# A change to a kernel

A Trainium2 kernel in raw Bass. Each change is traced through the code before it is run; then its result is given, and at the end why.

## The inputs

From the reference program:

~~~python
kernel_name = 'mk_decoder_postln_d1_seqx_r8_1fca56'
~~~

The reference program's inputs, by name, type and shape:

~~~text
x: float32 [32, 64, 512]
ctx_4096: float32 [32, 64, 512]
L0_attn_freqs_cos: float32 [1, 64]
L0_attn_freqs_sin: float32 [1, 64]
L0_attn_wq: float32 [4096, 512]
L0_attn_wk: float32 [1024, 512]
L0_attn_wv: float32 [1024, 512]
L0_attn_wo: float32 [512, 4096]
L0_attn_k_cache: float32 [128, 32, 8, 128]
L0_attn_v_cache: float32 [128, 32, 8, 128]
L0_attn_block_idx: int32 [16]
L0_xattn_Wq: float32 [512, 4096]
L0_xattn_bq: float32 [4096]
L0_xattn_Wkv: float32 [512, 2048]
L0_xattn_bkv: float32 [2048]
L0_xattn_Wo: float32 [4096, 512]
L0_xattn_bo: float32 [512]
L0_ffn_W: float32 [512, 512]
L0_ffn_b: float32 [512]
L0_ffn_A: float32 [8, 512, 16]
L0_ffn_B: float32 [8, 16, 512]
L0_ffn_p_scores: float32 [8]
~~~

## The kernel

This version passes the check below. Parts that the changes do not touch are left out, as marked.

~~~python
import concourse.bass as bass
from concourse import mybir
from contextlib import ExitStack
F32 = mybir.dt.float32
F32R = mybir.dt.float32r
I32 = mybir.dt.int32
U32 = mybir.dt.uint32
ALU = mybir.AluOpType
ACT = mybir.ActivationFunctionType
AX = mybir.AxisListType
D = 512
T = 2048
NT = T // 128
NC = D // 128
NH = 32
G = 8
HD = 128
KEYS = 576
HALF = KEYS // 2
SCALE = float(HD) ** -0.5
LN_EPS = 1e-5
E_R = 128
class Count:
    def __init__(self, h):
        self.h, self.n = h, 0
class Queue:
    def __init__(self):
        self.ops, self.seen = [], {}
    def wait(self, *tokens):
        for t in tokens:
            if t is None:
                continue
            if isinstance(t, list):
                self.wait(*t)
                continue
            c, v = t
            if self.seen.get(id(c), 0) < v:
                self.seen[id(c)] = v
                self.ops.append(lambda e, h=c.h, v=v: e.wait_ge(h, v))
    def do(self, fn, count=None, by=1):
        if count is None:
            self.ops.append(fn)
            return None
        self.ops.append(lambda e: fn(e).then_inc(count.h, by))
        count.n += by
        return (count, count.n)
    def run(self, e):
        for op in self.ops:
            op(e)
def decoder_kernel(nc, x, ctx_in, fcos, fsin, wq, wk, wv, wo, k_cache, v_cache, block_idx,
                   xWq, xbq, xWkv, xbkv, xWo, xbo, fW, fb, fA, fB, fp, out):
    with ExitStack() as top:
        pe, dve, act, pool, sp = Queue(), Queue(), Queue(), Queue(), Queue()
        def sem(name):
            return Count(top.enter_context(nc.semaphore(name)))
        def sb(name, shape, dt=F32, scope=top):
            return scope.enter_context(nc.sbuf_tensor(name, shape, dt))
        def pair(name, shape, scope=top):
            return sb(name + "h", shape, F32R, scope), sb(name + "l", shape, F32R, scope)
        def f(ap):
            return ap.bitcast(F32)
# ... lines 62 to 64 left out
        bank = [top.enter_context(nc.psum_tensor(f"bank{i}", [128, 512], F32)) for i in range(2)]
        big = [top.enter_context(nc.psum_tensor(f"big{i}", [128, 2, 512], F32)) for i in range(3)]
# ... lines 67 to 86 left out
        c_kv = sem("c_kv")
# ... lines 88 to 107 left out
        c_add = sem("c_add")
        c_ln = sem("c_ln")
        c_lna = sem("c_lna")
        c_bo = sem("c_bo")
# ... lines 112 to 115 left out
        c_ffa = sem("c_ffa")
        c_ffd = sem("c_ffd")
        c_out = sem("c_out")
        ident = sb("ident", [128, 128])
        xacc = sb("xacc", [128, NT, D])
# ... lines 121 to 125 left out
        xTh, xTl = pair("xT", [128, NC, T])
        wqh, wql = pair("wqT", [128, 4, NC, 128])
        wkvh, wkvl = pair("wkvT", [128, NC, 128])
        raw = sb("raw", [128, 3, 512])
        t_id0 = pool.do(lambda e: e.memset(ident[:, :], 0.0), c_init)
        pool.wait(t_id0)
        t_id = pool.do(lambda e: e.affine_select(
            out=ident[:, :], in_=ident[:, :], compare_op=ALU.not_equal, fill=1.0, base=0,
            pattern=[[-1, 128]], channel_multiplier=1), c_init)
        t_x = []
        def load_x(q):
            w = 1 if q == 0 else 4
            for a in range(4 * q, 4 * q + 4, w):
                t = sp.do(lambda e, a=a: e.dma_start(
                    xacc[:, a:a + w, :], xf[128 * a:128 * a + 128 * w, :].rearrange("(t p) d -> p t d", p=128)),
                    c_x[a if q == 0 else q + 3], 16)
                t_x.extend([t] * w)
        def products(dst, terms, count, first=True, final=True):
            tok = None
            for i, (a, b) in enumerate(terms):
                end = i == len(terms) - 1
                tok = pe.do(lambda e, a=a, b=b, s=first and i == 0, z=final and end:
                            e.matmul(dst, a, b, start=s, stop=z), count if end else None)
            return tok
        def split3(ah, al, bh, bl):
            return [(ah, bh), (ah, bl), (al, bh)]
        def transposes(dst, srcs, count):
            tok = None
            for i, s in enumerate(srcs):
                tok = pe.do(lambda e, i=i, s=s: e.transpose(dst[:, 128 * i:128 * i + 128], s, ident[:, :]),
                            count if i == len(srcs) - 1 else None)
            return tok
        def hi_lo(src, hi, lo, t_src, t_free, c_hi, c_lo):
            act.wait(t_src, t_free)
            a = act.do(lambda e: e.activation(hi, src, ACT.Copy), c_hi)
            dve.wait(a)
            return dve.do(lambda e: e.tensor_tensor(lo, src, f(hi), ALU.subtract), c_lo)
        t_stat = {}
        def ln_stats(tiles, t_in):
            a, b = tiles[0], tiles[-1] + 1
            dve.wait(t_in)
            for tt in tiles:
                t = dve.do(lambda e, tt=tt: e.bn_stats(stat[:, tt, :], xacc[:, tt, :]), c_ln)
            dve.wait(t)
            for tt in tiles:
                t = dve.do(lambda e, tt=tt: e.bn_aggr(mv[:, tt, :], stat[:, tt, :]), c_ln)
            dve.wait(t)
            t = dve.do(lambda e: e.tensor_scalar(mv[:, a:b, 1], mv[:, a:b, 1], LN_EPS, None, ALU.add), c_ln)
            for tt in tiles:
                t_stat[tt] = t
        t_rstd = {}
        def ln_root(tiles):
            a, b = tiles[0], tiles[-1] + 1
            act.wait([t_stat[t] for t in tiles])
            t = act.do(lambda e: e.activation(rstd[:, a:b], mv[:, a:b, 1], ACT.Sqrt), c_lna)
            for tt in tiles:
                t_rstd[tt] = t
        def ln_rows(tiles):
            a, b = tiles[0], tiles[-1] + 1
            dve.wait([t_rstd[t] for t in tiles])
            t = dve.do(lambda e: e.reciprocal(rstd[:, a:b], rstd[:, a:b]), c_ln)
            dve.wait(t)
            for tt in tiles:
                t = dve.do(lambda e, tt=tt: e.tensor_scalar(
                    xacc[:, tt, :], xacc[:, tt, :], mv[:, tt, 0:1], rstd[:, tt:tt + 1],
                    ALU.subtract, ALU.mult), c_ln)
            return t
        one = ExitStack()
# ... lines 194 to 198 left out
        v4a, v4b = sb("v4a", [128, 2, 128], F32R, one), sb("v4b", [128, 2, 128], F32R, one)
        vtmp = sb("vtmp", [64, 128], F32R, one)
        P = sb("P", [128, 8, KEYS + 64], F32, one)
        pth, ptl = pair("pt", [128, 2, 512], one)
        qTh, qTl = pair("qT", [128, 2, 512], one)
        oh, ol = pair("oT", [128, 3, 512], one)
        cosb = sb("cosb", [128, 64], F32, one)
        sinb = sb("sinb", [128, 64], F32, one)
        ccol = sb("ccol", [128, 2], F32, one)
        cs2 = sb("cs2", [128, 1], F32, one)
        bidx = sb("bidx", [128, 4], I32, one)
        prow = sb("prow", [128, 1], I32, one)
        prowf = sb("prowf", [128, 1], F32, one)
        idx0 = sb("idx0", [128, 4], F32, one)
        idx = sb("idx", [128, G, 4], I32, one)
        nmx = sb("nmx", [128, 8], F32, one)
        rsum = sb("rsum", [128, 8], F32, one)
        rrec = sb("rrec", [128, 8], F32, one)
        load_x(0)
        bi = block_idx.rearrange("(k a) -> a k", a=4)
        for a in range(4):
            t_c = sp.do(lambda e, a=a: e.dma_start(
                bidx[32 * a:32 * a + 32, :], bi[a:a + 1, :].to_broadcast([32, 4]), allow_slow_non_contiguous=True), c_cst, 16)
        sp.do(lambda e: e.dma_start(cosb[:, :], fcos.to_broadcast([128, 64])), c_cst, 16)
        sp.do(lambda e: e.dma_start(sinb[:, :], fsin.to_broadcast([128, 64])), c_cst, 16)
        for i, v in enumerate((fcos, fsin)):
            t_c = sp.do(lambda e, i=i, v=v: e.dma_start(
                ccol[:, i:i + 1], v.rearrange("a (d o) -> (a d) o", o=1).unsqueeze(1).to_broadcast([64, 2, 1]),
                allow_slow_non_contiguous=True),
                c_cst, 16)
        t_row = t_id
        for a in range(4):
            pool.wait(t_row)
            t_row = pool.do(lambda e, a=a: e.iota(prow[32 * a:32 * a + 32, :], [[0, 1]], base=0,
                                                  channel_multiplier=8), c_init)
        def constants():
            dve.wait(t_c, t_row)
            t = dve.do(lambda e: e.tensor_copy(prowf[:, :], prow[:, :]), c_kvd)
            dve.wait(t)
            t = dve.do(lambda e: e.tensor_scalar(idx0[:, :], bidx[:, :], 256.0, prowf[:, 0:1], ALU.mult, ALU.add), c_kvd)
            dve.wait(t)
            for g in range(G):
                t_idx = dve.do(lambda e, g=g: e.tensor_scalar(idx[:, g, :], idx0[:, :], float(g), None, ALU.add), c_kvd)
            t = dve.do(lambda e: e.tensor_scalar(cosb[:, :], cosb[:, :], SCALE, None, ALU.mult), c_kvd)
            t = dve.do(lambda e: e.tensor_scalar(sinb[:, :], sinb[:, :], SCALE, None, ALU.mult), c_kvd)
            t = dve.do(lambda e: e.tensor_tensor(ccol[:, :], ccol[:, :], ccol[:, :], ALU.mult), c_kvd)
            dve.wait(t)
            t = dve.do(lambda e: e.tensor_tensor(cs2[:, :], ccol[:, 0:1], ccol[:, 1:2], ALU.add), c_kvd)
            dve.wait(t)
            t_rot = dve.do(lambda e: e.tensor_scalar(cs2[:, :], cs2[:, :], SCALE, None, ALU.mult), c_kvd)
            return t_idx, t_rot
        t_v4 = t_row
        for b in range(2):
            pool.wait(t_v4)
            t_v4 = pool.do(lambda e, b=b: e.memset(f(v4b[64:128, b, :]), 0.0), c_init)
        kc_v = k_cache.rearrange("n b h d -> (n b h) d")
# ... lines 255 to 265 left out
        def raw_slot():
            s = raw_n[0] % len(raws)
            raw_n[0] += 1
            sp.wait(raw_free[s])
            return s
        def load_raw(dst_view, src):
            s = raw_slot()
            return s, sp.do(lambda e: e.dma_start(dst_view(raws[s]), src), c_raw[s], 16)
        def load_bias():
            s = raw_slot()
            sp.do(lambda e: e.dma_start(raws[s][0:32, 0:128], xbq.rearrange("(h d) -> h d", d=128)), c_raw[s], 16)
            return s, sp.do(lambda e: e.dma_start(raws[s][32:48, 0:128], xbkv.rearrange("(h d) -> h d", d=128)),
                            c_raw[s], 16)
        def as_rows(r):
            return r
        def as_blocks(r):
            return r.rearrange("p (o d) -> p o d", d=128)
        m_free = [None]
        pt_free, pt_n = [None, None], [0]
        def pt_bank():
            b = pt_n[0] % 2
            pt_n[0] += 1
            pe.wait(pt_free[b])
            return b, ps_pt[b][:, :]
        def weight(loaded, hi, lo, t_free):
            s, t_in = loaded
            b, ps = pt_bank()
            pe.wait(t_in, t_id)
            t = transposes(ps, [raws[s][:, 128 * c:128 * c + 128] for c in range(4)], c_wtr)
            raw_free[s] = t
            pt_free[b] = hi_lo(ps, hi, lo, t, t_free, c_whi, c_wlo)
            return pt_free[b]
        def split_weight(key, loaded, hi, lo, t_free, by_chunk=False, low=None):
            s, t_in = loaded
            blk = raws[s].rearrange("p (c d) -> p c d", d=128) if by_chunk else raws[s]
            act.wait(t_in, t_free)
            a = act.do(lambda e: e.activation(hi, blk, ACT.Copy), c_whi)
            eng, count = low or (pool, c_wlp)
            eng.wait(a)
            t_w[key] = raw_free[s] = eng.do(lambda e: e.tensor_tensor(lo, blk, f(hi), ALU.subtract), count)
        def token_tile(ps, t_bank_free, srcs, t_in, col, t_free):
            pe.wait(t_in, t_id, t_bank_free)
            t = transposes(ps, srcs, c_xtr)
            lo = hi_lo(ps.rearrange("p (c t) -> p c t", c=NC), xTh[:, :, col:col + 128],
                       xTl[:, :, col:col + 128], t, t_free, c_xhi, c_xlo)
            return t, lo
        CT = 1024
        t_w, w_done = {}, {}
        t_ct = [None] * NT
# ... lines 315 to 319 left out
        def flat(ap):
            return ap.rearrange("p c d -> p (c d)")
        def gather(g, what, dst, src, count, t_free):
            pool.wait(t_idx, t_free)
            for b in range(4):
                t = pool.do(lambda e, b=b: e.indirect_dma_start(
                    dst[:, b, :], None, src, bass.IndirectOffsetOnAxis(ap=idx[:, g, b:b + 1].bitcast(U32), axis=0)),
                    count, 16)
            state[what] = t
        def task(kind, n):
            if kind == "wq":
                return ("wq", n, lambda: load_raw(as_rows, wq_v[n]))
            if kind == "wo":
                return ("wo", n, lambda: load_raw(as_blocks, wo_v[n]))
            if kind == "wk":
                return ("wk", n, lambda: load_raw(as_rows, wk_v[n]))
            if kind == "wv":
                return ("wv", n, lambda: load_raw(as_rows, wv_v[n]))
            if kind == "xwq":
                return (kind, n, lambda: load_raw(as_blocks, wq2_v[n]))
            if kind == "xwk":
                return (kind, n, lambda: load_raw(as_blocks, wkv2_v[n]))
            if kind == "ctx":
                return (kind, n, lambda: load_raw(as_rows, cf[128 * n:128 * n + 128, :]))
            if kind == "bias":
                return (kind, n, load_bias)
            return (kind, n, lambda: None)
        def run_task(kind, n, loaded):
            if kind == "wq":
                t_wq[n] = weight(loaded, flat(wqh[:, n % 4]), flat(wql[:, n % 4]), wq_done.get(n - 4))
# ... lines 350 to 383 left out
            elif kind == "kn":
                b = n % 2
                w, ps = pt_bank()
                pe.wait(state["wk"], t_xT[0])
                terms = []
                for c in range(NC):
# ... lines 390 to 416 left out
            elif kind == "vs":
                b = n % 2
                act.wait(state["gv"], v_done.get(n - 2))
                a = act.do(lambda e: e.activation(vh[:, b], rkv[:, :, :], ACT.Copy), c_kva)
                pool.wait(a)
                t = pool.do(lambda e: e.tensor_tensor(vl[:, b], rkv[:, :, :], f(vh[:, b]), ALU.subtract), c_kvp)
                state["rkv_done"] = t
                t_v[n] = [t]
            elif kind == "xwq":
                split_weight(("wq", n), loaded, flat(wqh[:, n % 4]), flat(wql[:, n % 4]), wq_done[NH - 4 + n % 4])
            elif kind == "xwk":
                split_weight(("wk", n), loaded, flat(wkvh[:, :, :]), flat(wkvl[:, :, :]), state["wkv_done"])
            elif kind == "ctx":
                s, t_in = loaded
                w, ps = pt_bank()
                raw_free[s], t_ct[n] = token_tile(ps, None, [raws[s][:, 128 * c:128 * c + 128] for c in range(NC)],
                                                  t_in, CT + 128 * n, t_qp[125])
                pt_free[w] = t_ct[n]
            elif kind == "bias":
                s, t_in = loaded
                w, ps = pt_bank()
                pe.wait(t_in, t_id)
                raw_free[s] = t = pe.do(lambda e: e.transpose(ps[:, 0:48], raws[s][0:48, 0:128], ident[0:48, 0:48]),
                                        c_xtr)
                dve.wait(t)
                state["bqk"] = pt_free[w] = dve.do(lambda e: e.tensor_copy(bqk[:, :], ps[:, 0:48]), c_kvd)
            elif kind == "xt":
                w, ps = pt_bank()
                _, t_xT[n // 4] = token_tile(ps, None, [xacc[:, n, 128 * c:128 * c + 128] for c in range(NC)],
                                             t_x[n], 128 * n, None)
                pt_free[w] = t_xT[n // 4]
            elif kind == "stats":
                ts = list(range(2 * n, 2 * n + 2))
                ln_stats(ts, [t_addx[t] for t in ts])
        pre = [task(*a)[2]() for a in (("wq", 0), ("wq", 1), ("wk", 0))]
        for q in range(1, 4):
            load_x(q)
        banks = [ps_o, big[0][:, 0, :], big[0][:, 1, :], big[1][:, 0, :], big[1][:, 1, :]]
        bank_free, turn = [None] * 5, [0]
        def x_tiles(q):
            for tt in range(4 * q, 4 * q + 4):
                b = turn[0] % 5
                turn[0] += 1
                _, t_xT[q] = token_tile(banks[b], bank_free[b], [xacc[:, tt, 128 * c:128 * c + 128] for c in range(NC)],
                                        t_x[tt], 128 * tt, None)
                bank_free[b] = t_xT[q]
        x_tiles(0)
        t_idx, t_rot = constants()
        run_task("gk", 0, None)
        run_task("wq", 0, pre[0])
        run_task("wq", 1, pre[1])
        x_tiles(1)
        run_task("wk", 0, pre[2])
        plan = {}
        for g in range(G):
            s = 16 * g
            plan[s] = [("wo", 4 * g)]
            plan[s + 1] = [("wo", 4 * g + 1)]
            plan[s + 2] = [("wq", 4 * g + 2)]
            plan[s + 3] = [("wq", 4 * g + 3)]
            plan[s + 8] = [("wo", 4 * g + 2)]
            plan[s + 9] = [("wo", 4 * g + 3)]
            if g + 1 < G:
                plan[s + 4] = [("gk", g + 1), ("wk", g + 1)]
                plan[s + 5] = [("rot", g + 1), ("kn", g + 1), ("gv", g + 1)]
                plan[s + 6] = [("kT", g + 1)]
                plan[s + 7] = [("vs", g + 1)]
                plan[s + 10] = [("wv", g + 1)]
                plan[s + 11] = [("vn", g + 1)]
                plan[s + 12] = [("wq", 4 * g + 4)]
                plan[s + 13] = [("wq", 4 * g + 5)]
        for n, a in ((-1, ("xt", 12)), (-1, ("xt", 13)), (-1, ("xt", 14)), (-1, ("xt", 15)), (-1, ("vs", 0)),
                     (117, ("xwk", 0)), (118, ("xwq", 0)), (119, ("xwq", 1)), (122, ("bias", 0)),
                     (123, ("ctx", 0)), (124, ("ctx", 1)),
                     (125, ("xwq", 2)), (126, ("xwq", 3)),
                     (127, ("ctx", 2)), (128, ("ctx", 3))):
            plan.setdefault(n, []).append(a)
        order = [(s, a) for s in sorted(plan) for a in plan[s]]
        queue = [(s, task(*a)) for s, a in order]
        pending = {}
        nxt = [0]
        def prefetch(upto):
            while nxt[0] < len(queue) and queue[nxt[0]][0] <= upto:
                s, (kind, n, load) = queue[nxt[0]]
                pending[(kind, n)] = load()
                nxt[0] += 1
        UNITS = 128
        t_qp, t_q, t_s, t_max, t_exp, t_rec, t_p = {}, {}, {}, {}, {}, {}, {}
        t_phi, t_bank = {}, {}
        t_tr, t_plo, t_pv, t_olo, t_wod = {}, {}, {}, {}, {}
        t_addx = [None] * NT
        t_wop = {}
        def head(u):
            return 2 * (u // 8) + u % 2
        def qg(u):
            return (u % 8) // 2
        def q_pe(u, a=0, z=12):
            h, c0 = head(u), 512 * qg(u)
            pe.wait(t_wq[h], t_xT[qg(u)], m_free[0])
            terms = []
            for c in range(NC):
                terms += split3(wqh[:, h % 4, c, :], wql[:, h % 4, c, :],
                                xTh[:, c, c0:c0 + 512], xTl[:, c, c0:c0 + 512])
            t = products(ps_m, terms[a:z], c_q if z == 12 else None, first=a == 0, final=z == 12)
            if z == 12:
                wq_done[h] = t_qp[u] = t
        def q_out(u):
            t_q[u] = hi_lo(ps_m, qTh[:, u % 2], qTl[:, u % 2], t_qp[u], t_s.get(4 * (u - 2) + 3), c_qhi, c_qlo)
            m_free[0] = t_q[u]
        def s_pe(u, t):
            i, b = 4 * u + t, (head(u) // 4) % 2
            pe.wait(t_q[u], t_kT[head(u) // 4], t_kn[head(u) // 4], t_exp.get(i - 2))
            a, z = 128 * t, 128 * t + 128
            dst = ps_s[i % 2]
# ... lines 531 to 539 left out
        def s_max(u, t):
            i = 4 * u + t
            dve.wait(t_s[i])
            t_max[i] = dve.do(lambda e: e.tensor_reduce(
                nmx[:, i % 8:i % 8 + 1], ps_s[i % 2][:, :, 0:HALF], AX.XY, ALU.max, negate=True), c_max)
        def s_exp(u, t):
            i = 4 * u + t
            act.wait(t_max[i], t_tr.get(5 * (u - 2) + 4))
            t_exp[i] = act.do(lambda e: e.activation(
                P[:, i % 8, 0:KEYS].rearrange("p (k n) -> p k n", k=2), ps_s[i % 2][:, :, 0:HALF], ACT.Exp,
                bias=nmx[:, i % 8:i % 8 + 1], scale=1.0, accum_out=rsum[:, i % 8:i % 8 + 1]), c_exp)
        def s_norm(u, t):
            i = 4 * u + t
            dve.wait(t_exp[i])
            dve.do(lambda e: e.tensor_copy(P[:, i % 8, KEYS:KEYS + 64], P[:, i % 8, 512:KEYS]), c_dup)
            t_rec[i] = dve.do(lambda e: e.reciprocal(rrec[:, i % 8:i % 8 + 1], rsum[:, i % 8:i % 8 + 1]), c_rec)
            pool.wait((c_dup, c_dup.n), t_rec[i])
            t_p[i] = pool.do(lambda e: e.tensor_scalar(
                P[:, i % 8, :], P[:, i % 8, :], rrec[:, i % 8:i % 8 + 1], 1.0, ALU.mult, ALU.mult), c_p)
        def tr_pe(u, j):
            k = 5 * u + j
            b, ps = pt_bank()
            t_bank[k] = b
            for t in range(4):
                src = P[:, (4 * u + t) % 8, 128 * j:128 * j + 128]
                pe.wait(t_p[4 * u + t])
                t_tr[k] = pe.do(lambda e, t=t, src=src: e.transpose(ps[:, 128 * t:128 * t + 128], src, ident[:, :]),
                                c_tr if t == 3 else None)
        def tr_hi(u, j):
            k = 5 * u + j
            act.wait(t_tr[k], t_pv.get(k - 2))
            t_phi[k] = act.do(lambda e: e.activation(pth[:, k % 2], ps_pt[t_bank[k]][:, :], ACT.Copy), c_phi)
        def tr_lo(u, j):
            k = 5 * u + j
            dve.wait(t_phi[k])
            t_plo[k] = pt_free[t_bank[k]] = dve.do(lambda e: e.tensor_tensor(
                ptl[:, k % 2], ps_pt[t_bank[k]][:, :], f(pth[:, k % 2]), ALU.subtract), c_plo)
# ... lines 577 to 589 left out
        def o_out(u):
            t_olo[u] = hi_lo(ps_o, oh[:, u % 3], ol[:, u % 3], t_pv[5 * u + 4], t_wod.get(u - 3), c_ohi, c_olo)
        def m_bank(u, t):
            return ps_s[0][:, 0, :] if u == UNITS - 1 and t % 2 else ps_m
        def wo_pe(u, t):
            a, z, tt = 128 * t, 128 * t + 128, 4 * qg(u) + t
            pe.wait(t_olo[u], t_wo[head(u - 1)], t_wo[head(u)], m_free[0] if m_bank(u, t) is ps_m else t_exp[4 * u + 3],
                    t_addx[tt - 2] if u == UNITS - 1 and t >= 2 else None)
            terms = []
            for w in (u - 1, u):
                h = head(w)
                terms += split3(oh[:, w % 3, a:z], ol[:, w % 3, a:z], woh[:, h % 3], wol[:, h % 3])
            tok = products(m_bank(u, t), terms, c_wo)
            for w in (u - 1, u):
                t_wod[w] = tok
                wo_done[head(w)] = tok
            t_wop[tt] = tok
        def wo_add(u, t):
            tt = 4 * qg(u) + t
            dve.wait(t_wop[tt], t_addx[tt])
            t_addx[tt] = dve.do(lambda e: e.tensor_tensor(
                xacc[:, tt, :], m_bank(u, t), xacc[:, tt, :], ALU.add), c_add)
            if m_bank(u, t) is ps_m:
                m_free[0] = t_addx[tt]
        def wo_steps(u):
            w, half = (u - 1, 0) if u % 2 == 0 else (u - 2, 1)
            return [(w, 2 * half), (w, 2 * half + 1)] if 1 <= w < UNITS else []
        def real(u):
            return 0 <= u < UNITS
        q_pe(0)
        q_out(0)
        run_task("kn", 0, None)
        run_task("rot", 0, None)
        q_pe(1)
        run_task("kT", 0, None)
        run_task("gv", 0, None)
        run_task("wv", 0, task("wv", 0)[2]())
        x_tiles(2)
        run_task("vn", 0, None)
        pe.wait(bank_free)
        prefetch(1)
        on_pe = ("wq", "wo", "wk", "wv", "kn", "vn", "kT", "ctx", "xt")
        for u in range(-1, UNITS + 2):
            nxt_, cur, todo = real(u + 1), real(u), wo_steps(u)
            prefetch(u + 2)
            def new(fn, t):
                if nxt_:
                    fn(u + 1, t)
            def old(fn, j):
                if cur:
                    fn(u, j)
            def wo_do(fn, i):
                if todo:
                    fn(*todo[i])
            new(s_pe, 0)
            if real(u + 2):
                q_out(u + 2)
            old(tr_hi, 1)
            new(s_max, 0)
            old(tr_lo, 1)
            new(s_exp, 0)
            old(pv_pe, 0)
            wo_do(wo_pe, 0)
            new(s_norm, 0)
            old(tr_pe, 2)
            wo_do(wo_add, 0)
            new(s_pe, 1)
            old(tr_hi, 2)
            new(s_max, 1)
            old(tr_lo, 2)
            new(s_exp, 1)
            old(pv_pe, 1)
            old(tr_pe, 3)
# ... lines 663 to 699 left out
        def barrier(engines):
            toks = [(c, c.n) for c in counts if c.n]
            for e in engines:
                e.wait(toks)
# ... lines 704 to 709 left out
        HT = NT // 2
# ... lines 711 to 729 left out
        GG = 2 * G
        STEPS = 4 * GG
        def blocks_at(g, s):
            if s == 0:
                return [("wo", 4 * g + j) for j in range(4)]
            if g == GG - 1:
                return {1: [("fw", 0), ("fw", 1)], 2: [("fw", 2), ("fw", 3), ("fa", 0), ("fb", 0)]}.get(s, [])
            if s == 1:
                a = [("wk", g + 2)] if g + 2 < GG else []
                return a + ([("wv", g + 2), ("wv", g + 3)] if g % 2 == 0 and g + 2 < GG else [])
            if s == 2:
                return [("wq", 4 * (g + 1) + j) for j in range(4)]
            return []
        def tiles_at(g, s):
            return [HT + 2 * s, HT + 2 * s + 1] if g == G - 1 else []
        line = [("wv", 0), ("wv", 1)] + [("ctx", t) for t in range(4, HT)] + [("wk", 1)]
        for n in range(STEPS):
            line += [("ctx", t) for t in tiles_at(n // 4, n % 4)] + blocks_at(n // 4, n % 4)
# ... lines 748 to 765 left out
        def ahead(upto):
            while at[0] < min(len(line), upto):
                fetched[line[at[0]]] = load2(*line[at[0]])
                at[0] += 1
        def take(kind, n):
            assert line[at[1]] == (kind, n), (line[at[1]], kind, n)
            ahead(at[1] + len(raws))
            at[1] += 1
            return fetched.pop((kind, n))
        def load_fa():
            r = raw_slot()
            for c in range(NC):
                t = sp.do(lambda e, c=c: e.dma_start(
                    raws[r][:, 128 * c:128 * c + 128].rearrange("p (x r) -> p x r", r=16),
                    fA[:, 128 * c:128 * c + 128, :].rearrange("x p r -> p x r")), c_raw[r], 16)
            return r, t
        def wk_at(g):
            return (wkh2[:, :], wkl2[:, :]) if g % 2 else (flat(wkvh[:, :, :]), flat(wkvl[:, :, :]))
        FA = CT + 512
# ... lines 785 to 812 left out
        q_banks = ps_q + [ps_tp, ps_w, ps_sc[:, 0, :], ps_sc[:, 1, :]] + ps_ov
        ov_free = [None, None]
        def q_bank():
            b = q_turn[0] % q_ring[0]
            q_turn[0] += 1
            pe.wait(q_free[b])
            return b, q_banks[b]
        def tile_bank(tt, over):
            if over:
                pe.wait(ov_free[tt % 2])
                return ov_free, tt % 2, ps_ov[tt % 2]
            b, ps = q_bank()
            return q_free, b, ps
        t_x2 = [None] * NT
        x2_done, ct_done = [None] * 4, [None] * 4
        def ctx_tile(tt, over=False):
            s, t_in = take("ctx", tt)
            i = tt % HT
            free, b, ps = tile_bank(tt, over)
            raw_free[s], t_ct[tt] = token_tile(ps, None, [raws[s][:, 128 * c:128 * c + 128] for c in range(NC)], t_in,
                                               CT + 128 * i, ct_done[i // 2])
            free[b] = t_ct[tt]
        def x2_tile(tt, t_in, over=False):
            i = tt % HT
            free, b, ps = tile_bank(tt, over)
            t, t_x2[tt] = token_tile(ps, None, [xacc[:, tt, 128 * c:128 * c + 128] for c in range(NC)], t_in,
                                     128 * i, x2_done[i // 2])
            free[b] = t_x2[tt]
            pool.wait(t, t_bob)
            t_addx[tt] = pool.do(lambda e: e.tensor_tensor(xacc[:, tt, :], xacc[:, tt, :], bob[:, :], ALU.add), c_bo)
        t_x3, t_x3t, t_l3 = [None] * NT, [None] * NT, [None] * NT
        def normal3(tiles):
            ln_stats(tiles, [t_addx[t] for t in tiles])
            ln_root(tiles)
            t = ln_rows(tiles)
            for tt in tiles:
                t_l3[tt] = t
        def x3_tile(tt, t_free, over=False):
            free, b, ps = tile_bank(tt, over)
            t_x3t[tt], t_x3[tt] = token_tile(ps, None, [xacc[:, tt, 128 * c:128 * c + 128] for c in range(NC)],
                                             t_l3[tt], 128 * (tt % 8), t_free)
            free[b] = t_x3[tt]
        def rows2(g, s):
            return [HT * (g // G) + 2 * s, HT * (g // G) + 2 * s + 1]
        t_q2, t_k2, t_v2, t_s2, t_p2, t_pt2, t_pv2, t_o2 = {}, {}, {}, {}, {}, {}, {}, {}
        t_wo2, t_tr2 = {}, {}
        w_free = [None]
        def qproj(n, p):
            g, s = n // 4, n % 4
            c0 = 256 * s
            b, ps = q_bank()
            pe.wait([t_x2[t] for t in rows2(g, s)])
            for j in range(2):
                h = 4 * g + 2 * p + j
                pe.wait(t_w[("wq", h)])
                terms = []
                for c in range(NC):
                    terms += split3(wqh[:, h % 4, c], wql[:, h % 4, c], xTh[:, c, c0:c0 + 256], xTl[:, c, c0:c0 + 256])
                t = products(ps[:, 256 * j:256 * j + 256], terms, c_q)
                w_done[("wq", h)] = t
            x2_done[s] = t
            views = []
            act.wait(t, t_s2.get(n - 1), t_bqk)
            for j in range(2):
                h = (4 * g + 2 * p + j) % NH
                hi, lo = q2h[:, :, p, 64 * j:64 * j + 64], q2l[:, :, p, 64 * j:64 * j + 64]
                src = ps[:, 256 * j:256 * j + 256].rearrange("p (b i) -> p b i", i=64)
                views.append((hi, lo, src, bqk[:, h:h + 1]))
                a = act.do(lambda e, hi=hi, src=src, h=h: e.activation(
                    hi, src, ACT.Identity, bias=bqk[:, h:h + 1]), c_qhi)
            dve.wait(a)
            for hi, lo, src, bq in views:
                t = dve.do(lambda e, hi=hi, lo=lo, src=src, bq=bq: e.scalar_tensor_tensor(
                    lo, src, bq, f(hi), ALU.add, ALU.subtract), c_qlo)
            q_free[b] = t_q2[n] = t
        def kproj(g, s):
            c0 = CT + 256 * s
            wh, wl = wk_at(g)
            b, ps = q_bank()
            pe.wait(t_w[("wk", g)], [t_ct[t] for t in rows2(g, s)])
            terms = []
            for c in range(NC):
                w = slice(128 * c, 128 * c + 128)
                terms += split3(wh[:, w], wl[:, w], xTh[:, c, c0:c0 + 256], xTl[:, c, c0:c0 + 256])
            t = products(ps[:, 0:256], terms, c_kv)
            w_done[("wk", g)] = t
            ct_done[s] = t
            src = ps[:, 0:256].rearrange("p (b i) -> p b i", i=64)
            hi, lo = k2[:, 4 * s:4 * s + 4, 0, :], k2[:, 4 * s:4 * s + 4, 1, :]
            bk = bqk[:, 32 + g % G:33 + g % G]
            act.wait(t, t_s2.get(4 * (g - 1) + s), t_bqk)
            a = act.do(lambda e: e.activation(hi, src, ACT.Identity, bias=bk), c_kva)
            dve.wait(a)
            q_free[b] = t_k2[(g, s)] = dve.do(lambda e: e.scalar_tensor_tensor(
                lo, src, bk, f(hi), ALU.add, ALU.subtract), c_kvd)
        def vproj(g, s):
            b, ps = q_bank()
            pe.wait(t_w[("wv", g)], t_w[("wv", g + 1)], [t_ct[t] for t in rows2(g, s)])
            for i in range(2):
                a0 = CT + 256 * s + 128 * i
                terms = []
                for c in range(NC):
                    terms += split3(xTh[:, c, a0:a0 + 128], xTl[:, c, a0:a0 + 128], flat(wvh2[:, c]), flat(wvl2[:, c]))
                t = products(ps[:, 256 * i:256 * i + 256], terms, c_kv)
            w_done[("wv", g)] = w_done[("wv", g + 1)] = t
            ct_done[s] = t
# ... lines 919 to 921 left out
        def scores2(n):
            g, s = n // 4, n % 4
            pe.wait(t_q2[n], t_k2[(g, s)], t_p2.get(("add", n - 1)))
            tok = []
            for bp in range(2):
# ... lines 927 to 934 left out
            for bp in range(2):
                ab = ps_sc[:, bp, :].rearrange("p (x a k) -> p x a k", a=2, k=64)
                low = sB[:, bp].rearrange("p (x k) -> p x k", k=64)
                dst = P2[:, bp].rearrange("p (x k) -> p x k", k=64)
                act.wait(tok[bp], t_p2.get(("add", n - 1)))
                a = act.do(lambda e, low=low, ab=ab: e.activation(low, ab[:, :, 1, :], ACT.Copy), c_sub)
                dve.wait(a, t_tr2.get(n - 1))
# ... lines 942 to 952 left out
        def softmax2(n):
            pv = flat(P2[:, :, :]).rearrange("p (x k) -> p x k", k=64)
            dve.wait(t_p2[("exp", n)])
            a = dve.do(lambda e: e.tensor_reduce(sm2[:, :], pv, AX.X, ALU.add), c_sum)
            dve.wait(a)
            a = dve.do(lambda e: e.reciprocal(sm2[:, :], sm2[:, :]), c_rec)
            pool.wait(a)
            t_p2[n] = pool.do(lambda e: e.tensor_tensor(
                pv, pv, sm2[:, :].unsqueeze(2).to_broadcast([128, 8, 64]), ALU.mult), c_p)
        def turn2(n):
            pe.wait(t_p2[n], t_pt2.get(n - 1))
            t_tr2[n] = transposes(ps_tp, [flat(P2[:, :, :])[:, 128 * b:128 * b + 128] for b in range(4)], c_tr)
            t_pt2[n] = hi_lo(ps_tp, p2h[:, :], p2l[:, :], t_tr2[n], t_pv2.get(n - 1), c_phi, c_plo)
# ... lines 966 to 985 left out
        def wo2(n, i):
# ... lines 987 to 996 left out
            for j in range(4):
                pe.wait(t_w[("wo", 4 * g + j)])
                t = products(ps, split3(o2h[:, 4 * i + j], o2l[:, 4 * i + j], uh[:, j], ul[:, j]),
                             c_wo if j == 3 else None, first=j == 0, final=j == 3)
            for j in range(4):
                w_done[("wo", 4 * g + j)] = t
            t_wo2[n] = t
            dve.wait(t, t_addx[tt])
            free[b] = t_addx[tt] = dve.do(lambda e: e.tensor_tensor(
                xacc[:, tt, :], ps, xacc[:, tt, :], ALU.add), c_add)
        ps_u = bank[0][:, :]
        def low_rank_pe(q, t_free):
            c0 = 512 * (q % 2)
            pe.wait([t_x3[t] for t in range(4 * q, 4 * q + 4)], t_w[("fa", 0)], t_free, t_pt2[STEPS - 1])
            terms = []
            for c in range(NC):
                terms += split3(xTh[:, c, FA:FA + 128], xTl[:, c, FA:FA + 128],
                                xTh[:, c, c0:c0 + 512], xTl[:, c, c0:c0 + 512])
            return products(ps_u, terms, c_ff)
# ... lines 1016 to 1033 left out
        def rows(tiles):
            t = ln_rows(tiles)
            for tt in tiles:
                t_ln[tt] = t
# ... lines 1038 to 1048 left out
        for tt in (0, 1):
# ... lines 1050 to 1056 left out
        for tt in (2, 3):
# ... lines 1058 to 1062 left out
        for tt in (4, 5):
# ... lines 1064 to 1068 left out
        for n in range(STEPS):
# ... lines 1070 to 1109 left out
            if g + 1 < GG:
                kproj(g + 1, s)
                if g % 2 == 1:
                    vproj(g + 1, s)
            if not early and not last:
                for a in work[2:]:
                    weight2(*a)
            if n < 4:
                ts = [HT + 2 * n, HT + 2 * n + 1]
                ln_stats(ts, [t_addx[t] for t in ts])
                ln_root(ts)
                rows(ts)
            if g == G + 1:
                normal3(rows2(0, s))
        t_ur = low_rank_pe(0, None)
        x3_tile(4, x2_done[2])
        wo2(STEPS - 1, 0)
        wo2(STEPS - 1, 1)
        pe.wait(t_p2[("add", STEPS - 1)], ov_free, w_free)
        barrier((dve, act, pool, sp))
        two.close()
        three = ExitStack()
        fbb = sb("fbb", [128, 512], F32, three)
        uTh, uTl = pair("uT", [128, 512], three)
        z = sb("z", [128, 2, 512], F32, three)
        junk = sb("junk", [128, 2, 512], F32, three)
        nrm = sb("nrm", [128, NT, 2], F32, three)
        nz = sb("nz", [128, NT, 2], F32, three)
        gam = sb("gam", [128, NT], F32, three)
        t_fbb = sp.do(lambda e: e.dma_start(fbb[:, :], fb.rearrange("(a d) -> a d", a=1).to_broadcast([128, 512])),
                      c_fbb, 16)
        ps_z = [big[1][:, 0, :], big[1][:, 1, :]]
        ps_mm = [big[2][:, 0, :], big[2][:, 1, :], bank[1][:, :]]
        z_free, mm_free, zs_free = [None, None], [None] * 3, [None, None]
        t_u, u_free, uslot = {}, None, None
        t_zz, t_nz, t_res, x3_done = {}, {}, {}, {}
        def low_rank_out(t):
            act.wait(t, uslot, t_pcol)
            a = act.do(lambda e: e.activation(uTh[:, :], ps_u, ACT.Identity, scale=pcol[:, 0:1]), c_ffa)
            dve.wait(a)
            return dve.do(lambda e: e.scalar_tensor_tensor(
                uTl[:, :], ps_u, pcol[:, 0:1], f(uTh[:, :]), ALU.mult, ALU.subtract), c_ffd)
        def z_pe(tt):
            b, s = tt % 2, slice(128 * (tt % 8), 128 * (tt % 8) + 128)
            pe.wait(z_free[b], t_x3[tt], [t_w[("fw", o)] for o in range(4)])
            terms = []
            for c in range(NC):
                terms += split3(xTh[:, c, s], xTl[:, c, s], xTh[:, c, CT:CT + 512], xTl[:, c, CT:CT + 512])
            x3_done[tt] = products(ps_z[b], terms, c_ff)
        def z_out(tt):
            b = tt % 2
            dve.wait(x3_done[tt], zs_free[b], t_fbb)
            z_free[b] = t_zz[tt] = dve.do(lambda e: e.tensor_tensor(z[:, b, :], ps_z[b], fbb[:, :], ALU.add), c_ffd)
            pool.wait(t_zz[tt], t_x3t[tt])
            t_res[tt] = pool.do(lambda e: e.tensor_tensor(
                xacc[:, tt, :], xacc[:, tt, :], z[:, b, :], ALU.add), c_bo)
        def m_pe(tt):
            mb, us = tt % 3, slice(128 * (tt % 4), 128 * (tt % 4) + 128)
            pe.wait(t_u[tt // 4], mm_free[mb], t_w[("fb", 0)])
            return products(ps_mm[mb], split3(uTh[:, us], uTl[:, us], flat(wkvh[:, :, :]), flat(wkvl[:, :, :])), c_ff)
        def norms(tt, t):
            b, mb = tt % 2, tt % 3
            act.wait(t_zz[tt], t_nz.get(tt - 1))
            act.do(lambda e: e.activation(junk[:, 0, :], z[:, b, :], ACT.Square, accum_out=nrm[:, tt, 0:1]), c_ffa)
            act.wait(t)
            a = act.do(lambda e: e.activation(junk[:, 1, :], ps_mm[mb], ACT.Square, accum_out=nrm[:, tt, 1:2]), c_ffa)
            act.wait(a)
            t_nz[tt] = act.do(lambda e: e.activation(nz[:, tt, :], nrm[:, tt, :], ACT.Sqrt), c_ffa)
            zs_free[b] = [t_nz[tt], t_res[tt]]
        def mix(tt):
            mb = tt % 3
            n0, n1, gm = nz[:, tt, 0:1], nz[:, tt, 1:2], gam[:, tt:tt + 1]
            dve.wait(t_nz[tt])
            d = dve.do(lambda e: e.tensor_scalar(n1, n1, 1e-6, None, ALU.add), c_ffd)
            yield
            dve.wait(d)
            d = dve.do(lambda e: e.reciprocal(n1, n1), c_ffd)
            yield
            dve.wait(d)
            d = dve.do(lambda e: e.scalar_tensor_tensor(gm, n0, 0.5, n1, ALU.mult, ALU.mult), c_ffd)
            yield
            dve.wait(d)
            d = dve.do(lambda e: e.tensor_scalar(gm, gm, 1.0, None, ALU.min), c_ffd)
            yield
            dve.wait(d, t_res[tt])
            mm_free[mb] = t_addx[tt] = dve.do(lambda e: e.scalar_tensor_tensor(
                xacc[:, tt, :], ps_mm[mb], gm, xacc[:, tt, :], ALU.mult, ALU.add), c_add)
        def measure(tiles):
            a, b = tiles[0], tiles[-1] + 1
            dve.wait([t_addx[t] for t in tiles])
            for tt in tiles:
                t = dve.do(lambda e, tt=tt: e.bn_stats(stat[:, tt, :], xacc[:, tt, :]), c_ln)
                yield
            dve.wait(t)
            for tt in tiles:
                t = dve.do(lambda e, tt=tt: e.bn_aggr(mv[:, tt, :], stat[:, tt, :]), c_ln)
            yield
            dve.wait(t)
            t = dve.do(lambda e: e.tensor_scalar(mv[:, a:b, 1], mv[:, a:b, 1], LN_EPS, None, ALU.add), c_ln)
            for tt in tiles:
                t_stat[tt] = t
            ln_root(tiles)
        def finish(tiles):
            a, b = tiles[0], tiles[-1] + 1
            dve.wait([t_rstd[t] for t in tiles])
# ... lines 1215 to 1217 left out
            for tt in tiles:
                t = dve.do(lambda e, tt=tt: e.tensor_scalar(
                    xacc[:, tt, :], xacc[:, tt, :], mv[:, tt, 0:1], rstd[:, tt:tt + 1],
                    ALU.subtract, ALU.mult), c_ln)
                yield
            sp.wait(t)
            t_out.append(sp.do(lambda e: e.dma_start(
                of[128 * a:128 * b, :].rearrange("(t p) d -> p t d", p=128), xacc[:, a:b, :]), c_out, 16))
        def in_turn(*parts):
            parts = list(parts)
            while parts:
                for p in list(parts):
                    try:
                        next(p)
                    except StopIteration:
                        parts.remove(p)
        t_out = []
        u_free = t_u[0] = low_rank_out(t_ur)
        for tt in range(NT):
# ... lines 1237 to 1263 left out
        def _(e):
            sp.run(e)
        @block.gpsimd
        def _(e):
            pool.run(e)
        @block.scalar
        def _(e):
            act.run(e)
        @block.vector
        def _(e):
            dve.run(e)
        @block.tensor
        def _(e):
            pe.run(e)
_INS = ['x', 'ctx_4096', 'L0_attn_freqs_cos', 'L0_attn_freqs_sin', 'L0_attn_wq', 'L0_attn_wk', 'L0_attn_wv',
# ... lines 1279 to 1281 left out
def kernel(**inputs):
# ... lines 1283 to 1287 left out
    for name in _INS:
        a = np.ascontiguousarray(inputs[name])
        arrays[f"in_{name}"] = a
        args.append(nc.dram_tensor(f"in_{name}", a.shape, mybir.dt.from_np(a.dtype), kind="ExternalInput").ap())
    o = nc.dram_tensor("out_0", (32, 64, 512), F32, kind="ExternalOutput").ap()
# ... lines 1293 to 1296 left out
~~~

## The check

Each version is built for the chip and then run in the instruction-level simulator with its race detector on. The run must end, and the outputs must be finite and agree with the reference within bounds. A version can fail by a data race, a semaphore race, a deadlock, NaN or inf, wrong values, a read of memory that it has not written, or a refusal by the build. The simulator fills memory that was never written with NaN and refuses most reads of bytes that still belong to an earlier tile. The race detector takes semaphore waits and drains, with what follows from them, as order. Queue order serves between TensorE's matmuls and transposes, except in the row-tile case below; on another engine it does not order a compute instruction's write after an earlier compute instruction's read, whatever the distance. It also counts as data races, when nothing orders them, two engines on one PSUM bank and 32-partition quadrant, reads included; two matmuls from different row tiles of one tiling mode into one bank and quadrant; and two Pool instructions in which different Q7 cores both read or both write the same 16 partitions, the cores being counted from each operand's start partition. A wait on an engine's compute instruction covers its earlier compute instructions. Most reads of SBUF or PSUM bytes last written under another tensor's name are refused, padding included.

## Change 1, to the kernel above

~~~diff
--- before.py
+++ after.py
@@ -214,7 +214,6 @@
         nmx = sb("nmx", [128, 8], F32, one)
         rsum = sb("rsum", [128, 8], F32, one)
         rrec = sb("rrec", [128, 8], F32, one)
-        load_x(0)
         bi = block_idx.rearrange("(k a) -> a k", a=4)
         for a in range(4):
             t_c = sp.do(lambda e, a=a: e.dma_start(
@@ -448,7 +447,8 @@
             elif kind == "stats":
                 ts = list(range(2 * n, 2 * n + 2))
                 ln_stats(ts, [t_addx[t] for t in ts])
-        pre = [task(*a)[2]() for a in (("wq", 0), ("wq", 1), ("wk", 0))]
+        load_x(0)
+        pre = [task(*a)[2]() for a in (("wq", 0), ("wk", 0), ("wq", 1))]
         for q in range(1, 4):
             load_x(q)
         banks = [ps_o, big[0][:, 0, :], big[0][:, 1, :], big[1][:, 0, :], big[1][:, 1, :]]
@@ -460,13 +460,11 @@
                 _, t_xT[q] = token_tile(banks[b], bank_free[b], [xacc[:, tt, 128 * c:128 * c + 128] for c in range(NC)],
                                         t_x[tt], 128 * tt, None)
                 bank_free[b] = t_xT[q]
-        x_tiles(0)
         t_idx, t_rot = constants()
         run_task("gk", 0, None)
+        x_tiles(0)
         run_task("wq", 0, pre[0])
-        run_task("wq", 1, pre[1])
-        x_tiles(1)
-        run_task("wk", 0, pre[2])
+        run_task("wk", 0, pre[1])
         plan = {}
         for g in range(G):
             s = 16 * g
@@ -485,11 +483,12 @@
                 plan[s + 11] = [("vn", g + 1)]
                 plan[s + 12] = [("wq", 4 * g + 4)]
                 plan[s + 13] = [("wq", 4 * g + 5)]
-        for n, a in ((-1, ("xt", 12)), (-1, ("xt", 13)), (-1, ("xt", 14)), (-1, ("xt", 15)), (-1, ("vs", 0)),
+        for n, a in ((-1, ("xt", 8)), (-1, ("xt", 9)), (-1, ("xt", 10)), (-1, ("xt", 11)), (-1, ("vs", 0)),
+                     (0, ("xt", 12)), (1, ("xt", 13)), (1, ("xt", 14)), (2, ("xt", 15)),
                      (117, ("xwk", 0)), (118, ("xwq", 0)), (119, ("xwq", 1)), (122, ("bias", 0)),
                      (123, ("ctx", 0)), (124, ("ctx", 1)),
-                     (125, ("xwq", 2)), (126, ("xwq", 3)),
-                     (127, ("ctx", 2)), (128, ("ctx", 3))):
+                     (125, ("ctx", 2)), (126, ("ctx", 3)),
+                     (127, ("xwq", 2)), (128, ("xwq", 3))):
             plan.setdefault(n, []).append(a)
         order = [(s, a) for s in sorted(plan) for a in plan[s]]
         queue = [(s, task(*a)) for s, a in order]
@@ -617,17 +616,26 @@
         def real(u):
             return 0 <= u < UNITS
         q_pe(0)
+        run_task("kn", 0, None)
         q_out(0)
-        run_task("kn", 0, None)
+        run_task("wq", 1, pre[2])
         run_task("rot", 0, None)
         q_pe(1)
+        x_tiles(1)
         run_task("kT", 0, None)
         run_task("gv", 0, None)
         run_task("wv", 0, task("wv", 0)[2]())
-        x_tiles(2)
         run_task("vn", 0, None)
         pe.wait(bank_free)
         prefetch(1)
+        t_first = {}
+        def first_keys(s):
+            ps, c0 = big[s][:, 1 - s, :], CT + 256 * s
+            pe.wait(t_exp[4 * UNITS - 1], t_w[("wk", 0)], t_ct[2 * s], t_ct[2 * s + 1])
+            terms = []
+            for c in range(NC):
+                terms += split3(wkvh[:, c, :], wkvl[:, c, :], xTh[:, c, c0:c0 + 256], xTl[:, c, c0:c0 + 256])
+            t_first[s] = products(ps[:, 0:256], terms, c_kv)
         on_pe = ("wq", "wo", "wk", "wv", "kn", "vn", "kT", "ctx", "xt")
         for u in range(-1, UNITS + 2):
             nxt_, cur, todo = real(u + 1), real(u), wo_steps(u)
@@ -641,6 +649,8 @@
             def wo_do(fn, i):
                 if todo:
                     fn(*todo[i])
+            if u >= UNITS - 1 and u - UNITS + 1 < 2:
+                first_keys(u - UNITS + 1)
             new(s_pe, 0)
             if real(u + 2):
                 q_out(u + 2)
@@ -888,13 +898,17 @@
         def kproj(g, s):
             c0 = CT + 256 * s
             wh, wl = wk_at(g)
-            b, ps = q_bank()
-            pe.wait(t_w[("wk", g)], [t_ct[t] for t in rows2(g, s)])
-            terms = []
-            for c in range(NC):
-                w = slice(128 * c, 128 * c + 128)
-                terms += split3(wh[:, w], wl[:, w], xTh[:, c, c0:c0 + 256], xTl[:, c, c0:c0 + 256])
-            t = products(ps[:, 0:256], terms, c_kv)
+            if g == 0 and s in t_first:
+                b, t = (1, 4)[s], t_first[s]
+                ps = q_banks[b]
+            else:
+                b, ps = q_bank()
+                pe.wait(t_w[("wk", g)], [t_ct[t] for t in rows2(g, s)])
+                terms = []
+                for c in range(NC):
+                    w = slice(128 * c, 128 * c + 128)
+                    terms += split3(wh[:, w], wl[:, w], xTh[:, c, c0:c0 + 256], xTl[:, c, c0:c0 + 256])
+                t = products(ps[:, 0:256], terms, c_kv)
             w_done[("wk", g)] = t
             ct_done[s] = t
             src = ps[:, 0:256].rearrange("p (b i) -> p b i", i=64)
@@ -1133,6 +1147,7 @@
         uTh, uTl = pair("uT", [128, 512], three)
         z = sb("z", [128, 2, 512], F32, three)
         junk = sb("junk", [128, 2, 512], F32, three)
+        gm_m = sb("gm_m", [128, 2, 512], F32, three)
         nrm = sb("nrm", [128, NT, 2], F32, three)
         nz = sb("nz", [128, NT, 2], F32, three)
         gam = sb("gam", [128, NT], F32, three)
@@ -1191,9 +1206,17 @@
             dve.wait(d)
             d = dve.do(lambda e: e.tensor_scalar(gm, gm, 1.0, None, ALU.min), c_ffd)
             yield
-            dve.wait(d, t_res[tt])
-            mm_free[mb] = t_addx[tt] = dve.do(lambda e: e.scalar_tensor_tensor(
-                xacc[:, tt, :], ps_mm[mb], gm, xacc[:, tt, :], ALU.mult, ALU.add), c_add)
+            if tt >= NT - 3:
+                dve.wait(d, t_res[tt])
+                mm_free[mb] = t_addx[tt] = dve.do(lambda e: e.scalar_tensor_tensor(
+                    xacc[:, tt, :], ps_mm[mb], gm, xacc[:, tt, :], ALU.mult, ALU.add), c_add)
+                return
+            b = tt % 2
+            act.wait(d, t_addx[tt - 2] if tt >= 2 else None)
+            mm_free[mb] = a = act.do(lambda e: e.activation(gm_m[:, b, :], ps_mm[mb], ACT.Copy, scale=gm), c_ffa)
+            pool.wait(a, t_res[tt])
+            t_addx[tt] = pool.do(lambda e: e.tensor_tensor(
+                xacc[:, tt, :], xacc[:, tt, :], gm_m[:, b, :], ALU.add), c_bo)
         def measure(tiles):
             a, b = tiles[0], tiles[-1] + 1
             dve.wait([t_addx[t] for t in tiles])
~~~

### Trace

1. Hunks in order.
 - `load_x(0)` moves behind the constant loads on SP (xacc tiles 0–3, c_x).
 - `pre` is reordered to wq0, wk0, wq1 (raw slots 0, 1, 2).
 - `x_tiles(0)` follows `constants()` and the gk task. `x_tiles(1)` moves after `q_pe(1)`, and wq1 runs later.
 - The plan gets xt 8–11 at -1, xt 12 at 0, 13 and 14 at 1, and 15 at 2. ctx 2, 3 move to 125, 126, and xwq 2, 3 to 127, 128.
 - kn 0 precedes `q_out(0)`, and `x_tiles(2)` is removed.
 - `first_keys(s)` is new. It writes big[0][:,1] and big[1][:,0] and counts on c_kv.
 - `first_keys` is called at u=127 and u=128.
 - `kproj(0, 0)` and `kproj(0, 1)` take those products, with bank indices 1 and 4.
 - gm_m is new, [128,2,512] F32.
 - `mix` for tt<13 goes through ACT and Pool instead of DVE.

2. Start order. Does every consumer still find its load? `t_x` is filled by `load_x(0)` and then q=1..3, so the tile order is unchanged. `constants()` waits `t_c, t_row`, both issued earlier. The gather waits `t_idx`, which `constants()` returns before gk runs. The pairing holds: `run_task("wk", 0, pre[1])` and `run_task("wq", 1, pre[2])`. All three raw slots are released by these tasks before `task("wv", 0)[2]()` takes the next one.

3. x_tiles banks. `x_tiles(0)` takes banks 0,1,2,3 and `x_tiles(1)` takes 4,0,1,2. Each passes `bank_free[b]` to `pe.wait`. `pe.wait(bank_free)` still precedes the main loop, so s_pe cannot overwrite an unread tile. `q_pe(0)` and `q_pe(1)` both have qg 0 and need only `t_xT[0]`. The kn task waits `state["wk"], t_xT[0]`, both set. `q_pe(1)` waits `m_free[0]`, which `q_out(0)` sets before it.

4. Later xT chunks. When is `t_xT[3]` first needed? `q_out(u+2)` at the top of iteration u implies that `q_pe(u+3)` is emitted in iteration u, though its lines are left out. Units 2 and 3 need chunk 1, which is ready before the loop. Unit 4 (iteration 1) needs chunk 2, finished at -1. Unit 6 (iteration 3) needs chunk 3, whose last tile is xt 15 at 2. The transposes read xacc tiles 12–15 before any `wo_add` reaches qg 3. That add waits a later PE token, which covers the earlier transposes.

5. pt banks in iterations 0–2. Every pt task sets `pt_free[w]` before the next task allocates. A tr_pe whose tr_lo has not been emitted yet would leave `pt_free` stale, and two tasks in a row could then wrap onto its bank. Iteration 0 now has wo 0 and xt 12; iteration 1 has wo 1, xt 13 and xt 14. "wo" stands in `on_pe`. In the old plan the printed entries for u>=0 show at most one evident pt task per step. Where these tasks sit relative to tr_pe and tr_lo is left out (663–699), so this stays open as a risk.

6. ctx and raw slots at the end. ctx n writes columns 1024+128n up to 1535, which is chunk 2. The last reader is unit 125, and `t_free` is `t_qp[125]`, emitted at about iteration 122. Moving ctx 2, 3 to 125, 126 is therefore ordered. Prefetch holds steps u..u+2: at 123 these are ctx 0, 1, 2, at 124 ctx 1, 2, 3, at 125 ctx 2, 3 and xwq 2. That is three each time, and the allocation `raw` has three parts. xwq 2, 3 wait `wq_done[30]` and `wq_done[31]`, set by then.

7. first_keys inputs. At u=127 s=0 needs `t_exp[511]`, emitted in iteration 126 because `new` runs unit 127 there. `t_ct[0]` and `t_ct[1]` come from 123 and 124; s=1 at u=128 needs ctx 2 and 3 from 125 and 126. `t_w[("wk",0)]` is set at 117, and its Pool token follows an ACT wait. No token is None, and none is emitted later than its wait.

8. first_keys banks. Can anything still use big[0][:,1] or big[1][:,0]? Score banks end with `t_exp[511]`, which waits the last max, so DVE reads are covered too. For the last unit `m_bank` uses `ps_s[0][:, 0, :]`. The initial `banks` list fits ps_s being big[0] and big[1], so the m bank is big[0][:,0], a different bank. PSUM conflicts are counted per bank and quadrant, as the Trainium skill's PSUM page states, so there is no clash here.

9. kproj's reading. `b, t = (1, 4)[s], t_first[s]` with `ps = q_banks[b]` must name the same banks. ps_q and ps_sc are assigned in left-out lines. Phase three's `t_pt2[STEPS - 1]` wait for bank[0], and its waits for "add", ov and w before using big[1], big[2] and bank[1], fit ps_q = the halves of big[0] and leave big[1] possible for ps_sc. Then index 1 is big[0][:,1], and index 4 is `ps_sc[:, 0, :]` = big[1][:,0].

10. Could `q_bank()` hand out bank 1 or 4 before `kproj(0, s)`? `q_free` is set only at kproj's end, so an earlier ctx or x2 tile taking that bank would destroy the products. The calls in 1038–1068 are left out. ctx 0–3 are ready at the phase start, which makes early kproj calls plausible. This is a second open risk. Afterwards `q_free[b] = t_k2` protects the bank.

11. gm_m space. It adds 4096 B to phase three. The named items there are fbb 2048, uT 4096, z 4096, junk 4096 and small ones, about 19 KiB with gm_m. Phase one's printed scope has P alone at 20480 B, plus pt 8192, qT 8192 and oT 12288. Phase three is smaller than that, so space closes.

12. mix, tt=0, 2, 12. ACT waits `d` (gam written) and, for tt>=2, `t_addx[tt-2]`, the Pool read of the same gm_m slot. For tt=2 slot 0 waits Pool's add of tile 0; for tt=12, that of tile 10. Pool waits `a, t_res[tt]` before reading gm_m and xacc. gm_m is written under its own name before each read. Pool reads only SBUF; ACT reads PSUM and writes SBUF. A [128,1] scale is what the ScalarE page of the Trainium skill allows.

13. mix, bank reuse and the tail. `mm_free[mb] = a` follows ACT's last read, and the earlier Square on that bank is on ACT too, covered by the same token. Tiles 13–15 keep the DVE path, with `dve.wait(d, t_res[tt])`. `measure` waits `t_addx`, now a Pool token for the early tiles. Does c_bo mix producers? Only Pool increments it, and c_ffa only ACT. Every wait names an already emitted token, so the queues cannot form a cycle.

14. Weighing. No printed line gives a fault. The riskiest accesses are the pt banks under several tasks per iteration (step 5) and the products held unguarded until kproj (step 10). The first would show as a race, the second as a race or as wrong values. On the printed side, `t_exp[4 * UNITS - 1]` closes first_keys' bank takeover and `t_addx[tt - 2]` closes gm_m reuse. The forecast is a pass, with moderate confidence.

Verdict before the run: it passes the check (chance of passing: 66 in 100).

### Result

The version passed the check.

## Why change 1 passed

A near version failed with a data race:

~~~text
RaceCondition: Single-core race (core 0)
READ(xacc) without proper synchronization with prior op WRITE(xacc) which is Pool instruction #808, but this READ is only synchronized with Pool instructions through #807.
Prior Instruction I-2994 :  PL TensorTensor wait:S[c_ffd]>=2 out=[dt.float32@xacc_set:[[8192, 128], [1, 512]]] in=[dt.float32@xacc_set:[[8192, 128], [1, 512]], dt.float32@z_set:[[1024, 128], [1, 512]]] op=AluOpType.add  update:S[c_bo]++1
Current Instruction I-2998 :  PL TensorTensor wait:S[c_ffa]>=8 out=[dt.float32@xacc_set:[[8192, 128], [1, 512]]] in=[dt.float32@xacc_set:[[8192, 128], [1, 512]], dt.float32@gm_m_set:[[1024, 128], [1, 512]]] op=AluOpType.add  update:S[c_bo]++1
~~~

From that version to this one:

~~~diff
--- before.py
+++ after.py
@@ -1215,5 +1215,5 @@
             act.wait(d, t_addx[tt - 2] if tt >= 2 else None)
             mm_free[mb] = a = act.do(lambda e: e.activation(gm_m[:, b, :], ps_mm[mb], ACT.Copy, scale=gm), c_ffa)
-            pool.wait(a)
+            pool.wait(a, t_res[tt])
             t_addx[tt] = pool.do(lambda e: e.tensor_tensor(
                 xacc[:, tt, :], xacc[:, tt, :], gm_m[:, b, :], ALU.add), c_bo)
~~~

The place where it could most easily have broken is the second Pool add in `mix`. `z_out` has Pool update `xacc[:, tt, :]` with z and keeps the token `t_res[tt]`. For tt below 13, `mix` then has Pool update the same tile with `gm_m`. What keeps it right is `pool.wait(a, t_res[tt])`.

The near version has `pool.wait(a)`. Its message names the pair: I-2994 adds z into xacc, I-2998 adds gm_m into the same xacc range, and the read is "only synchronized with Pool instructions through #807" while the writer is #808. Token `a` follows ACT's scaled copy, which waits for `d` on DVE and possibly an older Pool add. None of these names `t_res[tt]`, and in the message's case none covers it. Before the change `dve.wait(d, t_res[tt])` protected the combined DVE operation, and tiles 13 to 15 keep it.

The deciding rule is the message's: queue order on Pool does not order a read after an earlier write. The Trainium skill's GPSIMD page warns of stale reads when a different Q7 core wrote the partitions. Here both operands cover the same partitions, so the same core serves both adds, and harm on a chip from the missing wait is not run.

The trace in hindsight. Step 12 decided it: it names Pool's wait on `a, t_res[tt]` before the xacc read, though it does not say that Pool's queue alone would not suffice.

Step 10, "`q_free` is set only at kproj's end": `qproj` sets it too, and the tile functions do through `free[b]`.

Step 11, "about 19 KiB": the named tensors total 18,752 bytes, about 18.3 KiB; the conclusion stands.

Steps 5, 8, 9 and 10 rest on left-out lines or inferred bank names; step 13's "Every wait names an already emitted token" also reaches past the printed lines. The pass settles the doubts of steps 5 and 10 for the simulator.

To carry over. When an in-place accumulation moves from DVE to Pool behind an earlier Pool write of the same tile, check that the second Pool instruction waits on the first one's token, even though both sit on one queue.
